# Ordering of the vector engine's closing per-block normalisation in a fused two-layer gated graph network with decayed neighbour aggregation

A Trainium2 kernel in raw Bass, reviewed for correctness before it was run.

## The reference

~~~python
import numpy as np
import jax
import jax.numpy as jnp
def _softmax(x, axis=-1):
    return jax.nn.softmax(x, axis=axis)
def _gelu(x):
    return jax.nn.gelu(x, approximate=True)
def _silu(x):
    return jax.nn.silu(x)
def _sigmoid(x):
    return jax.nn.sigmoid(x)
def _layernorm(x, axis=-1, eps=1e-5):
    m = jnp.mean(x, axis=axis, keepdims=True)
    v = jnp.var(x, axis=axis, keepdims=True)
    return (x - m) / jnp.sqrt(v + eps)
def _scatter_add(tgt, idx, src, axis=0):
    return tgt.at[idx].add(src)
def _segment_sum(src, seg, n):
    return jax.ops.segment_sum(src, seg, n)
kernel_name = 'mk_adj_resnorm_d2_adj_64_ac3c1c'
def setup_inputs(seed: int = 0):
    np.random.seed(seed)
    _w = jnp.asarray
    def _rec_inputs():
        import jax
        import jax.numpy as jnp
        _gk = jax.random.key(seed)
        x = 0.0002141 + 1 * jax.random.normal(jax.random.fold_in(_gk, 1), (4096, 64), jnp.float32)
        _w = (1.0 + jnp.arange(4096, dtype=jnp.float32)) ** -0.5
        _w = _w / _w.mean()
        _pij = jnp.clip(0.000976562 * _w[:, None] * _w[None, :], 0.0, 1.0)
        _a = jax.random.uniform(jax.random.fold_in(_gk, 2), (4096, 4096)) < _pij
        _a = jnp.logical_or(_a, jnp.eye(4096, dtype=bool))
        _af = _a.astype(jnp.float32)
        _af = _af * jax.random.uniform(jax.random.fold_in(_gk, 3), (4096, 4096), jnp.float32, 0.05, 1)
        adj = _af
        return x, adj
    x, adj = _rec_inputs()
    def _L0_gnn_setup():
        import jax, jax.numpy as jnp
        import numpy as np
        N, D = (12288, 64)
        def _ggc(x, adj, W, wih, whh, bih, bhh):
            m = adj @ (x @ W)
            gi = m @ wih.T + bih
            gh = x @ whh.T + bhh
            i_r, i_z, i_n = jnp.split(gi, 3, axis=-1)
            h_r, h_z, h_n = jnp.split(gh, 3, axis=-1)
            r = jax.nn.sigmoid(i_r + h_r)
            z = jax.nn.sigmoid(i_z + h_z)
            n = jnp.tanh(i_n + r * h_n)
            return (1.0 - z) * n + z * x
        key = jax.random.key(seed)
        ks = jax.random.split(key, 8)
        s = 1.0 / np.sqrt(D)
        return {'x': jax.random.normal(ks[0], (N, D), jnp.float32), 'adj': jax.random.uniform(ks[1], (N, N), jnp.float32), 'W1': jax.random.normal(ks[2], (D, D), jnp.float32) * s, 'wih1': jax.random.normal(ks[3], (3 * D, D), jnp.float32) * s, 'whh1': jax.random.normal(ks[4], (3 * D, D), jnp.float32) * s, 'bih1': jnp.zeros((3 * D,), jnp.float32), 'bhh1': jnp.zeros((3 * D,), jnp.float32), 'W2': jax.random.normal(ks[5], (D, D), jnp.float32) * s, 'wih2': jax.random.normal(ks[6], (3 * D, D), jnp.float32) * s, 'whh2': jax.random.normal(ks[7], (3 * D, D), jnp.float32) * s, 'bih2': jnp.zeros((3 * D,), jnp.float32), 'bhh2': jnp.zeros((3 * D,), jnp.float32)}
    _L0_gnn_all = _L0_gnn_setup()
    _L0_gnn_in = {k: v for k, v in _L0_gnn_all.items() if k in ('W1', 'wih1', 'whh1', 'bih1', 'bhh1', 'W2', 'wih2', 'whh2', 'bih2', 'bhh2', )}
    del _L0_gnn_all
    def _L1_gnn_setup():
        import jax, jax.numpy as jnp
        import numpy as np
        N, D_IN, D_OUT = (8192, 64, 64)
        MAX_NEIGH = 100
        DECAY = 0.5
        key = jax.random.key(seed)
        k1, k2, k3, k4 = jax.random.split(key, 4)
        stdv = 1.0 / np.sqrt(D_OUT)
        inputs = {'input': jax.random.normal(k1, (N, D_IN), dtype=jnp.float32), 'adj': jax.random.randint(k2, (N, N), 0, 2).astype(jnp.float32), 'weight': jax.random.uniform(k3, (D_IN, D_OUT), minval=-stdv, maxval=stdv, dtype=jnp.float32), 'bias': jax.random.uniform(k4, (D_OUT,), minval=-stdv, maxval=stdv, dtype=jnp.float32)}
        return inputs
    _L1_gnn_all = _L1_gnn_setup()
    _L1_gnn_in = {k: v for k, v in _L1_gnn_all.items() if k in ('weight', 'bias', )}
    del _L1_gnn_all
    return {
        "x": x,
        "adj": adj,
        "L0_gnn_W1": _L0_gnn_in["W1"],
        "L0_gnn_wih1": _L0_gnn_in["wih1"],
        "L0_gnn_whh1": _L0_gnn_in["whh1"],
        "L0_gnn_bih1": _L0_gnn_in["bih1"],
        "L0_gnn_bhh1": _L0_gnn_in["bhh1"],
        "L0_gnn_W2": _L0_gnn_in["W2"],
        "L0_gnn_wih2": _L0_gnn_in["wih2"],
        "L0_gnn_whh2": _L0_gnn_in["whh2"],
        "L0_gnn_bih2": _L0_gnn_in["bih2"],
        "L0_gnn_bhh2": _L0_gnn_in["bhh2"],
        "L1_gnn_weight": _L1_gnn_in["weight"],
        "L1_gnn_bias": _L1_gnn_in["bias"],
    }
def reference(x, adj, L0_gnn_W1, L0_gnn_wih1, L0_gnn_whh1, L0_gnn_bih1, L0_gnn_bhh1, L0_gnn_W2, L0_gnn_wih2, L0_gnn_whh2, L0_gnn_bih2, L0_gnn_bhh2, L1_gnn_weight, L1_gnn_bias):
    import jax
    import jax.numpy as jnp
    def _L0_gnn_ref(x, adj, W1, wih1, whh1, bih1, bhh1, W2, wih2, whh2, bih2, bhh2):
        import jax, jax.numpy as jnp
        import numpy as np
        N, D = (12288, 64)
        def _ggc(x, adj, W, wih, whh, bih, bhh):
            m = adj @ (x @ W)
            gi = m @ wih.T + bih
            gh = x @ whh.T + bhh
            i_r, i_z, i_n = jnp.split(gi, 3, axis=-1)
            h_r, h_z, h_n = jnp.split(gh, 3, axis=-1)
            r = jax.nn.sigmoid(i_r + h_r)
            z = jax.nn.sigmoid(i_z + h_z)
            n = jnp.tanh(i_n + r * h_n)
            return (1.0 - z) * n + z * x
        h = jax.nn.relu(_ggc(x, adj, W1, wih1, whh1, bih1, bhh1))
        return jax.nn.relu(_ggc(h, adj, W2, wih2, whh2, bih2, bhh2))
    def _L1_gnn_ref(input, adj, weight, bias):
        import jax, jax.numpy as jnp
        import numpy as np
        N, D_IN, D_OUT = (8192, 64, 64)
        MAX_NEIGH = 100
        DECAY = 0.5
        support = input @ weight
        mask = (adj != 0).astype(support.dtype)
        rank = jnp.cumsum(mask, axis=1)
        deg = rank[:, -1:]
        k = jnp.minimum(deg, float(MAX_NEIGH))
        pos = rank - (deg - k)
        w = mask * jnp.where(pos > 0, DECAY ** (k - pos), 0.0)
        out = w @ support + bias
        return out
    x = _layernorm(x + _L0_gnn_ref(x, adj, L0_gnn_W1, L0_gnn_wih1, L0_gnn_whh1, L0_gnn_bih1, L0_gnn_bhh1, L0_gnn_W2, L0_gnn_wih2, L0_gnn_whh2, L0_gnn_bih2, L0_gnn_bhh2), axis=-1)
    x = _layernorm(x + _L1_gnn_ref(x, adj, L1_gnn_weight, L1_gnn_bias), axis=-1)
    return x
_drawn_inputs = setup_inputs
def setup_inputs(seed=0):
    import zlib
    import numpy as np
    out = dict(_drawn_inputs(seed))
    spreads = {'L0_gnn_bih1': (0.0, 0.391),
     'L0_gnn_bhh1': (0.0, 0.636),
     'L0_gnn_bih2': (0.0, 0.1),
     'L0_gnn_bhh2': (0.0, 0.377)}
    factors = {}
    for name, (base, spread) in spreads.items():
        noise = np.random.default_rng([zlib.crc32(name.encode()), seed]).standard_normal(out[name].shape)
        drawn = base * np.exp(spread * noise) if base else spread * noise
        out[name] = jnp.asarray(drawn.astype(out[name].dtype))
    for name, factor in factors.items():
        out[name] = (out[name] * factor).astype(out[name].dtype)
    return out
~~~

## The kernel before

This version failed with a data race:

~~~text
RaceCondition: Single-core race (core 0)
WRITE(y) without proper synchronization with prior op READ(y) which is DVE instruction #644, but this WRITE is only synchronized with DVE instructions through #643.
Prior Instruction I-2847 : DVE TensorTensor wait:S[rstd_made]>=9 out=[dt.float32@o_n_set:[[512, 128], [1, 256]]] in=[dt.float32@y_set:[[256, 128], [1, 256]], dt.float32@stat_set+16:[[20, 128], [1, 4], [0, 64]]] op=AluOpType.mult  update:S[o_made]++1
Current Instruction I-2852 : DVE TensorTensor wait:S[x1b_made]>=8 out=[dt.float32@y_set:[[256, 128], [1, 256]]] in=[dt.float32@bank2_set:[[512, 128], [1, 256]], dt.float32@s_in_set+256:[[2048, 128], [1, 256]]] op=AluOpType.add  update:S[y_made]++1
~~~

~~~python
from contextlib import ExitStack
import concourse.bass as bass
from concourse import mybir
F32 = mybir.dt.float32
BF16 = mybir.dt.bfloat16
F16 = mybir.dt.float16
U8 = mybir.dt.uint8
U16 = mybir.dt.uint16
I32 = mybir.dt.int32
ALU = mybir.AluOpType
ACT = mybir.ActivationFunctionType
AX_X = mybir.AxisListType.X
P = 128
N = 4096
D = 64
CW = 512
NCH = N // CW
KT = CW // P
NT = N // P
NP = NT // 2
PW = 2 * CW
SLOTS = 8
RING = 4
NEIGH = 100
BIG = 128
CODE_SHIFT = 27
EXP_ONE = 1 << 23
EPS = 1e-5
RSUMS = 2 * (NP - 1)
Q_GATES, Q_SIG, Q_T, Q_TANH, Q_H, Q_RELU = 1, 1, 2, 3, 4, 5
Q_NODE, Q_NODE_OUT = 6, 7
Q_X1T, Q_SUP, Q_SPLIT = 9, 10, 10
BLOCKS_LAG1 = {12: 0, 13: 1, 14: 2, 15: 3}
BLOCKS_LAG2 = {0: 4, 2: 5, 3: 6, 4: 7}
def build(nc, adj_t, x_t, x, w1, w2, wih1_t, whh1_t, wih2_t, whh2_t, bih1, bhh1, bih2, bhh2,
          weight_t, bias, out, h_dram):
    with ExitStack() as ctx:
        def sb(name, shape, dt):
            return ctx.enter_context(nc.sbuf_tensor(name, shape, dt))
        def sem(name):
            return ctx.enter_context(nc.semaphore(name))
        codes = sb("codes", [P, NCH * NT * CW], U8)
        x_t_sb = codes[0:D, (NCH - 1) * NT * CW:].bitcast(F32)
        stream = sb("stream", [P, SLOTS, PW], F32)
        s_in = sb("s_in", [P, NT * D], F32)
        x1b = s_in
        s_mid = sb("s_mid", [P, NT * D], F32)
        shared = sb("shared", [P, NCH * CW], F32)
        out_acc = shared[:, :]
        masks = shared[:, 0:RING * CW].bitcast(BF16)
        rsums = shared[:, RING * CW:2 * RING * CW].bitcast(BF16)
        wexp = sb("wexp", [P, 2, KT * CW], BF16)
        mx = sb("mx", [P, CW], F32)
        m_high_t = sb("m_high_t", [P, CW], F32)
        m_high = m_high_t[0:D, :]
        t_n = m_high_t[D:P, :]
        rz = sb("rz", [P, CW], F32)
        x1_t_n = sb("x1_t_n", [P, CW], F32)
        x1_t = x1_t_n[0:D, :]
        n_g = x1_t_n[D:P, :]
        h_c = sb("h_c", [P, CW], F32)
        x_n = sb("x_n", [P, KT, D], F32)
        y = sb("y", [P, KT, D], F32)
        sq = sb("sq", [P, KT, D], F32)
        x1 = sb("x1", [P, KT, D], F32)
        o_n = sb("o_n", [P, 2, KT, D], F32)
        stat = sb("stat", [P, 5, KT], F32)
        mhalf = sb("mhalf", [P, KT], F32)
        sup = sb("sup", [P, KT, 2, D], F16)
        w_rz = [sb(f"w_rz{i}", [P, P], F32) for i in range(2)]
        w_n = [sb(f"w_n{i}", [P, P], F32) for i in range(2)]
        w12 = sb("w12", [P, D], F32)
        b_i = sb("b_i", [P, 2], F32)
        b_h = sb("b_h", [P, 2], F32)
        b_rz = sb("b_rz", [P, 2], F32)
        b_n = sb("b_n", [P, 2], F32)
        w_t = sb("w_t", [P, D], F32)
        w_max = sb("w_max", [P, 4], F32)
        diag_s = sb("diag_s", [P, D], F32)
        unscale = sb("unscale", [P, D], F32)
        w_s = sb("w_s", [D, D], F32)
        bias_b = sb("bias_b", [P, KT, D], F32)
        ident = sb("ident", [P, P], F32)
        ident2 = sb("ident2", [P, D], F32)
        tri = sb("tri", [P, P], BF16)
        ones = sb("ones", [P, P], BF16)
        code_bias = sb("code_bias", [P, 1], F32)
        bank = [ctx.enter_context(nc.psum_tensor(f"bank{i}", [P, CW], F32)) for i in range(4)]
        m_acc, rz_ps, n_ps, node_ps = bank
        wide = [ctx.enter_context(nc.psum_tensor(f"wide{i}", [P, PW], F32)) for i in range(2)]
        cnt = wide
        out_ps = [wide[0][:, 0:CW], wide[1][:, 0:CW]]
        x_loaded = sem("x_loaded")
        consts_loaded = sem("consts_loaded")
        adj_in = [sem(f"adj_in{i}") for i in range(SLOTS)]
        pair_used = sem("pair_used")
        mask_made = sem("mask_made")
        rsum_made = sem("rsum_made")
        cnt_done = sem("cnt_done")
        codes_made = sem("codes_made")
        xw_done = sem("xw_done")
        xw_copied = sem("xw_copied")
        high_copied = sem("high_copied")
        low_copied = sem("low_copied")
        m_ready = sem("m_ready")
        state_in = sem("state_in")
        gates_done = sem("gates_done")
        rz_made = sem("rz_made")
        t_made = sem("t_made")
        n_made = sem("n_made")
        d_made = sem("d_made")
        h_made = sem("h_made")
        h_stored = sem("h_stored")
        node_done = sem("node_done")
        s_mid_made = sem("s_mid_made")
        x_n_in = sem("x_n_in")
        y_made = sem("y_made")
        stats = sem("stats")
        var_made = sem("var_made")
        rstd_made = sem("rstd_made")
        x1_made = sem("x1_made")
        x1b_made = sem("x1b_made")
        x1t_done = sem("x1t_done")
        x1t_copied = sem("x1t_copied")
        sup_done = sem("sup_done")
        sup_high = sem("sup_high")
        sup_made = sem("sup_made")
        wexp_made = sem("wexp_made")
        block_done = sem("block_done")
        acc_zeroed = sem("acc_zeroed")
        acc_added = sem("acc_added")
        turned = sem("turned")
        o_made = sem("o_made")
        out_stored = sem("out_stored")
        set_pool = sem("set_pool")
        set_dve = sem("set_dve")
        scale_made = sem("scale_made")
        set_pe = sem("set_pe")
        w_s_made = sem("w_s_made")
        SET_POOL = 10
        block = ctx.enter_context(nc.Block())
        @block.sync
        def _(sp):
            def slot_free(freed, with_mask):
                sp.wait_ge(pair_used, freed)
                if with_mask:
                    sp.wait_ge(mask_made, freed)
            def load(q, src):
                sp.dma_start(stream[:, q % SLOTS, :], src).then_inc(adj_in[q % SLOTS], 16)
            def state(g, src):
                if g is not None:
                    sp.wait_ge(d_made, g)
                sp.dma_start(mx[D:P, :], src).then_inc(state_in, 16)
            def pass1(ic, first):
                for q in range(NP):
                    if not first or q >= SLOTS:
                        slot_free(ic * NP + q - SLOTS + 1, True)
                    if q == NP - 1:
                        state(None if first else 3 * ic - 2, x_t[:, bass.ts(ic, CW)])
                    load(q, adj_t[ic, NP - 1 - q])
            def pass2(ic, first):
                for q in range(NP):
                    slot_free((NCH + ic) * NP + q - SLOTS + 1, first and q < SLOTS)
                    if q == NP - 1:
                        sp.wait_ge(h_stored, 16 * (ic + 1))
                        state(3 * (NCH + ic) - 2, h_dram[:, bass.ts(ic, CW)])
                        if not first:
                            sp.wait_ge(y_made, ic)
                        sp.dma_start(x_n[:, :, :], x[ic]).then_inc(x_n_in, 16)
                    load(q, adj_t[ic, q])
            pass1(0, True)
            with sp.Fori(1, NCH) as ic:
                pass1(ic, False)
            pass2(0, True)
            with sp.Fori(1, NCH) as ic:
                pass2(ic, False)
            for b in range(NCH):
                sp.wait_ge(o_made, b + 1)
                sp.dma_start(out[b], o_n[:, b % 2, :, :]).then_inc(out_stored, 16)
            sp.wait_ge(out_stored, 16 * NCH)
            sp.wait_ge(h_stored, 16 * NCH)
        @block.tensor
        def _(pe):
            pe.wait_ge(x_loaded, 32)
            targets = [rz_ps[:, :], n_ps[:, :], node_ps[:, :], cnt[0][:, 0:CW], cnt[0][:, CW:PW],
                       cnt[1][:, 0:CW], cnt[1][:, CW:PW]]
            for u in range(NCH):
                c = NCH - 1 - u
                if u == 7:
                    pe.wait_ge(xw_copied, 1)
                for k in range(KT):
                    last = nc.tensor.matmul(targets[u % 7][:, k * D:(k + 1) * D],
                                            x_t_sb[:, (c * KT + k) * P:(c * KT + k + 1) * P],
                                            w12[0:D, :], start=True, stop=True)
                last.then_inc(xw_done, 1)
            def product(ic, q, pair, s, npass):
                if q % SLOTS == q:
                    pe.wait_ge(adj_in[q % SLOTS], 16 * ((ic + npass * NCH) * (NP // SLOTS) + 1))
                else:
                    pe.wait_ge(adj_in[q % SLOTS], 16 * ((ic + npass * NCH) * (NP // SLOTS) + 2))
                for u in range(2):
                    t = 2 * pair + u
                    last = nc.tensor.matmul(m_acc[D * u:D * (u + 1), :], s[:, t * D:(t + 1) * D],
                                            stream[:, q % SLOTS, u * CW:(u + 1) * CW],
                                            start=(q == 0), stop=(q == NP - 1))
                last.then_inc(pair_used, 1)
            def counts(ic, q, early):
                pe.wait_ge(mask_made, ic * NP + q + 1)
                if not early:
                    pe.wait_ge(codes_made, ic * NP + q - 1)
                r = q % RING
                m = [masks[:, r * PW + u * CW:r * PW + (u + 1) * CW] for u in range(2)]
                s = [rsums[:, r * PW + u * CW:r * PW + (u + 1) * CW] for u in range(2)]
                c = cnt[q % 2]
                nc.tensor.matmul(c[:, CW:PW], tri[:, :], m[1], start=True, stop=(q == 0))
                nc.tensor.matmul(c[:, 0:CW], tri[:, :], m[0], start=True, stop=False)
                if q == 0:
                    nc.tensor.matmul(c[:, 0:CW], ones[:, :], m[1], start=False, stop=True)\
                        .then_inc(cnt_done, 1)
                    return
                pe.wait_ge(rsum_made, ic * RSUMS + 2 * q)
                nc.tensor.matmul(c[:, CW:PW], ones[:, :], s[1], start=False, stop=True)
                nc.tensor.matmul(c[:, 0:CW], ones[:, :], s[0], start=False, stop=True)\
                    .then_inc(cnt_done, 1)
            def gates(g, layer, first):
                pe.wait_ge(m_ready, g + 1)
                pe.wait_ge(state_in, 16 * (g + 1))
                if not first:
                    pe.wait_ge(h_made, g)
                nc.tensor.matmul(rz_ps[:, :], w_rz[layer][:, :], mx[:, :], start=True, stop=True)
                nc.tensor.matmul(n_ps[:, :], w_n[layer][:, :], mx[:, :], start=True, stop=True)\
                    .then_inc(gates_done, 1)
            def node(g, layer, first, freed):
                pe.wait_ge(h_made, g + 1)
                if not first:
                    pe.wait_ge(*freed)
                rhs = (w12, ident2)[layer][D:P, :]
                for k in range(KT):
                    last = nc.tensor.matmul(node_ps[:, k * D:(k + 1) * D],
                                            h_c[D:P, k * P:(k + 1) * P], rhs, start=True, stop=True)
                last.then_inc(node_done, 1)
            def x1_turn(c):
                pe.wait_ge(x1_made, c + 1)
                for k in range(KT):
                    last = nc.tensor.matmul(node_ps[0:D, k * P:(k + 1) * P], x1[:, k, :],
                                            ident[:, :], start=True, stop=True)
                last.then_inc(x1t_done, 1)
            def support(c):
                pe.wait_ge(x1t_copied, c + 1)
                for k in range(KT):
                    last = nc.tensor.matmul(node_ps[:, k * D:(k + 1) * D],
                                            x1_t[:, k * P:(k + 1) * P], w_s[:, :],
                                            start=True, stop=True)
                last.then_inc(sup_done, 1)
            def product_block(c, b, early=False):
                if b == 0:
                    pe.wait_ge(sup_made, c + 1)
                pe.wait_ge(wexp_made, c * NCH + b + 1)
                if not early:
                    pe.wait_ge(acc_added, c * NCH + b - 1)
                for k in range(KT):
                    last = nc.tensor.matmul(out_ps[b % 2], sup[:, k, :, :],
                                            wexp[:, b % 2, k * CW:(k + 1) * CW],
                                            start=(k == 0), stop=(k == KT - 1))
                last.then_inc(block_done, 1)
            def m_acc_free(g):
                pe.wait_ge(high_copied, g)
                pe.wait_ge(low_copied, g)
            def pass1(ic, first, second=False):
                for q in range(NP):
                    if q > 0:
                        product(ic, q, NP - 1 - q, s_in, 0)
                        counts(ic, q - 1, first and q < 3)
                    elif first:
                        product(ic, q, NP - 1 - q, s_in, 0)
                    else:
                        counts(ic - 1, NP - 1, False)
                        m_acc_free(ic)
                        product(ic, q, NP - 1 - q, s_in, 0)
                    if not first:
                        if q == Q_GATES:
                            gates(ic - 1, 0, second)
                        if q == Q_NODE:
                            node(ic - 1, 0, second, (s_mid_made, ic - 1))
            pe.wait_ge(scale_made, 1)
            pe.wait_ge(xw_copied, 3)
            nc.tensor.matmul(node_ps[0:D, 0:D], w_t[0:D, :], diag_s[0:D, :], start=True, stop=True)\
                .then_inc(set_pe, 1)
            pe.wait_ge(xw_copied, NCH)
            pe.wait_ge(set_pool, SET_POOL)
            pass1(0, True)
            pe.wait_ge(w_s_made, 1)
            pass1(1, False, True)
            with pe.Fori(2, NCH) as ic:
                pass1(ic, False)
            def pass2(ic, deferred):
                for q in range(NP):
                    if q == 0:
                        if deferred == 0:
                            counts(NCH - 1, NP - 1, False)
                        m_acc_free(NCH + ic)
                    if deferred == 0 and q == 0:
                        pe.wait_ge(s_mid_made, NCH - 1)
                    if deferred == 0 and q == NP - KT // 2:
                        pe.wait_ge(s_mid_made, NCH)
                    product(ic, q, q, s_mid, 1)
                    if q == Q_GATES:
                        gates(NCH + ic - 1, 1 if deferred else 0, False)
                    if q == Q_NODE:
                        if deferred == 0:
                            node(NCH - 1, 0, False, (s_mid_made, NCH - 1))
                        else:
                            node(NCH + ic - 1, 1, deferred == 1, (sup_made, ic - 1))
                    if deferred:
                        if q == Q_X1T:
                            x1_turn(ic - 1)
                        if q == Q_SUP:
                            support(ic - 1)
                        if q in BLOCKS_LAG1:
                            product_block(ic - 1, BLOCKS_LAG1[q], deferred == 1 and BLOCKS_LAG1[q] < 2)
                    if deferred == 2 and q in BLOCKS_LAG2:
                        product_block(ic - 2, BLOCKS_LAG2[q])
            pass2(0, 0)
            pe.wait_ge(s_mid_made, NCH)
            pass2(1, 1)
            with pe.Fori(2, NCH) as ic:
                pass2(ic, 2)
            gates(2 * NCH - 1, 1, False)
            for b in sorted(BLOCKS_LAG2.values()):
                product_block(NCH - 2, b)
            node(2 * NCH - 1, 1, False, (sup_made, NCH - 1))
            x1_turn(NCH - 1)
            support(NCH - 1)
            def turn(b):
                pe.wait_ge(acc_added, (NCH - 1) * NCH + b + 1)
                if b >= 2:
                    pe.wait_ge(y_made, NCH + b - 1)
                for k in range(KT):
                    last = nc.tensor.matmul((rz_ps, n_ps)[b % 2][:, k * D:(k + 1) * D],
                                            out_acc[:, b * CW + k * P:b * CW + (k + 1) * P],
                                            unscale[:, :], start=True, stop=True)
                last.then_inc(turned, 1)
            for b in range(NCH):
                product_block(NCH - 1, b)
                if b > 0:
                    turn(b - 1)
            turn(NCH - 1)
        @block.scalar
        def _(act):
            act.dma_start(x_t_sb, x_t).then_inc(x_loaded, 16)
            act.dma_start(w12[0:D, :], w1).then_inc(x_loaded, 16)
            act.dma_start(w12[D:P, :], w2).then_inc(consts_loaded, 16)
            for half in range(2):
                act.dma_start(w_t[half * D:(half + 1) * D, :], weight_t).then_inc(consts_loaded, 16)
            act.wait_ge(set_pool, 2)
            for i, (wih, whh, bi, bh) in enumerate(((wih1_t, whh1_t, bih1, bhh1),
                                                    (wih2_t, whh2_t, bih2, bhh2))):
                act.dma_start(w_rz[i][0:D, :], wih[:, 0:P]).then_inc(consts_loaded, 16)
                act.dma_start(w_rz[i][D:P, :], whh[:, 0:P]).then_inc(consts_loaded, 16)
                act.dma_start(w_n[i][0:D, D:P], wih[:, P:3 * D]).then_inc(consts_loaded, 16)
                act.dma_start(w_n[i][D:P, 0:D], whh[:, P:3 * D]).then_inc(consts_loaded, 16)
                act.dma_start(b_i[:, i:i + 1], bi[0:P, :]).then_inc(consts_loaded, 16)
                act.dma_start(b_h[:, i:i + 1], bh[0:P, :]).then_inc(consts_loaded, 16)
                act.dma_start(b_n[0:D, i:i + 1], bh[P:3 * D, :]).then_inc(consts_loaded, 16)
                act.dma_start(b_n[D:P, i:i + 1], bi[P:3 * D, :]).then_inc(consts_loaded, 16)
            act.dma_start(bias_b[:, :, :], bias).then_inc(consts_loaded, 16)
            def code(ic, q):
                act.wait_ge(cnt_done, ic * NP + q + 1)
                at = (NP - 1 - q) * PW
                nc.scalar.activation(codes[:, bass.ds(ic * (NT * CW) + at, PW)], cnt[q % 2][:, :],
                                     ACT.Relu, bias=code_bias[:, :]).then_inc(codes_made, 1)
            def high(g, first):
                act.wait_ge(pair_used, (g + 1) * NP)
                if not first:
                    act.wait_ge(m_ready, g)
                nc.scalar.activation(m_high, m_acc[D:P, :], ACT.Copy).then_inc(high_copied, 1)
            def sigmoids(g, layer, first):
                act.wait_ge(gates_done, g + 1)
                if not first:
                    act.wait_ge(d_made, 3 * g)
                nc.scalar.activation(rz[:, :], rz_ps[:, :], ACT.Sigmoid,
                                     bias=b_rz[:, layer:layer + 1]).then_inc(rz_made, 1)
            def tanh(g, layer):
                act.wait_ge(t_made, 2 * (g + 1))
                nc.scalar.activation(n_g, t_n, ACT.Tanh,
                                     bias=b_n[D:P, layer:layer + 1]).then_inc(n_made, 1)
            def relu(g, first, stored=None, store_to=None):
                act.wait_ge(d_made, 3 * (g + 1))
                if not first:
                    act.wait_ge(node_done, g)
                if stored is not None:
                    act.wait_ge(h_stored, stored)
                nc.scalar.activation(h_c[D:P, :], t_n, ACT.Relu).then_inc(h_made, 1)
                if store_to is not None:
                    act.wait_ge(h_made, g + 1)
                    act.dma_start(store_to, h_c[D:P, :]).then_inc(h_stored, 16)
            def x1_turned(c):
                act.wait_ge(x1t_done, c + 1)
                nc.scalar.activation(x1_t, node_ps[0:D, :], ACT.Copy).then_inc(x1t_copied, 1)
            def split_high(c, first):
                act.wait_ge(sup_done, c + 1)
                if not first:
                    act.wait_ge(block_done, c * NCH)
                nc.scalar.activation(sup[:, :, 0, :],
                                     node_ps[:, 0:KT * D].rearrange("p (k d) -> p k d", d=D),
                                     ACT.Copy).then_inc(sup_high, 1)
            def expand(c, b, early=False):
                if not early:
                    act.wait_ge(block_done, c * NCH + b - 1)
                at = b * NT * CW
                nc.scalar.activation(wexp[:, b % 2, :].bitcast(U16),
                                     codes[:, bass.ds(c * (KT * CW) + at, KT * CW)], ACT.Copy,
                                     scale=float(P)).then_inc(wexp_made, 1)
            act.wait_ge(set_pool, SET_POOL)
            act.wait_ge(set_dve, 4)
            def pass1(ic, first, second=False):
                for q in range(NP):
                    if not first and q == 0:
                        high(ic - 1, second)
                        code(ic - 1, NP - 1)
                    if q > 0:
                        code(ic, q - 1)
                    if not first:
                        if q == Q_SIG:
                            sigmoids(ic - 1, 0, second)
                        if q == Q_TANH:
                            tanh(ic - 1, 0)
                        if q == Q_RELU:
                            relu(ic - 1, second, None if second else 16 * (ic - 1),
                                 h_dram[:, bass.ts(ic - 1, CW)])
            pass1(0, True)
            pass1(1, False, True)
            with act.Fori(2, NCH) as ic:
                pass1(ic, False)
            def pass2(ic, deferred):
                g = NCH + ic - 1
                layer = 1 if deferred else 0
                ahead1 = {q - 1: b for q, b in BLOCKS_LAG1.items()}
                ahead2 = {q - 1: b for q, b in BLOCKS_LAG2.items() if q}
                for q in range(NP):
                    if q == 0:
                        high(g, False)
                        if deferred == 0:
                            code(NCH - 1, NP - 1)
                        if deferred == 2:
                            expand(ic - 2, BLOCKS_LAG2[0])
                    if q == Q_SIG:
                        sigmoids(g, layer, False)
                    if q == Q_TANH:
                        tanh(g, layer)
                    if q == Q_RELU:
                        if deferred == 0:
                            relu(g, False, 16 * (NCH - 1), h_dram[:, bass.ts(NCH - 1, CW)])
                        else:
                            relu(g, False, 16 * NCH if deferred == 1 else None)
                    if deferred:
                        if q == Q_X1T:
                            x1_turned(ic - 1)
                        if q == Q_SPLIT:
                            split_high(ic - 1, deferred == 1)
                        if q in ahead1:
                            expand(ic - 1, ahead1[q], deferred == 1 and ahead1[q] < 2)
                    if deferred == 2 and q in ahead2:
                        expand(ic - 2, ahead2[q])
            pass2(0, 0)
            pass2(1, 1)
            with act.Fori(2, NCH) as ic:
                pass2(ic, 2)
            g = 2 * NCH - 1
            high(g, False)
            expand(NCH - 2, 4)
            sigmoids(g, 1, False)
            expand(NCH - 2, 5)
            tanh(g, 1)
            expand(NCH - 2, 6)
            relu(g, False)
            expand(NCH - 2, 7)
            x1_turned(NCH - 1)
            split_high(NCH - 1, False)
            for b in range(NCH):
                expand(NCH - 1, b)
        @block.gpsimd
        def _(pool):
            for i in range(2):
                nc.gpsimd.memset(w_n[i][:, :], 0.0).then_inc(set_pool, 1)
            nc.gpsimd.memset(ident[:, :], 0.0).then_inc(set_pool, 1)
            nc.gpsimd.memset(tri[:, :], -1.0).then_inc(set_pool, 1)
            nc.gpsimd.memset(ones[:, :], -1.0).then_inc(set_pool, 1)
            nc.gpsimd.memset(code_bias[:, :], float(NEIGH - BIG)).then_inc(set_pool, 1)
            nc.gpsimd.memset(mhalf[:, :], -0.5).then_inc(set_pool, 1)
            pool.wait_ge(set_pool, 7)
            nc.gpsimd.affine_select(out=ident[:, :], in_=ident[:, :], compare_op=ALU.not_equal,
                                    fill=1.0, base=0, pattern=[[-1, P]],
                                    channel_multiplier=1).then_inc(set_pool, 1)
            nc.gpsimd.affine_select(out=tri[:, :], in_=tri[:, :], compare_op=ALU.is_gt, fill=0.0,
                                    base=0, pattern=[[-1, P]], channel_multiplier=1)\
                .then_inc(set_pool, 1)
            pool.wait_ge(set_pool, 9)
            nc.gpsimd.affine_select(out=tri[:, :], in_=tri[:, :], compare_op=ALU.not_equal,
                                    fill=float(BIG), base=0, pattern=[[-1, P]],
                                    channel_multiplier=1).then_inc(set_pool, SET_POOL - 9)
            pool.wait_ge(cnt_done, NCH * NP)
            pool.wait_ge(rsum_made, NCH * RSUMS)
            nc.gpsimd.memset(out_acc, 0.0).then_inc(acc_zeroed, 1)
            def rstd(c):
                pool.wait_ge(var_made, c + 1)
                nc.gpsimd.tensor_tensor(stat[:, 4, :], stat[:, 3, :], mhalf[:, :], ALU.pow)\
                    .then_inc(rstd_made, 1)
            def add_bias(c):
                pool.wait_ge(x1_made, c + 1)
                nc.gpsimd.tensor_tensor(
                    x1b[:, bass.ts(c, KT * D)].rearrange("p (k d) -> p k d", d=D),
                    x1[:, :, :], bias_b[:, :, :], ALU.add).then_inc(x1b_made, 1)
            pool.wait_ge(pair_used, NCH * NP)
            with pool.Fori(0, NCH) as c:
                rstd(c)
                add_bias(c)
            for b in range(NCH):
                rstd(NCH + b)
        @block.vector
        def _(dve):
            def xw_copy(u):
                c = NCH - 1 - u
                dve.wait_ge(xw_done, u + 1)
                src = [rz_ps[:, 0:KT * D], n_ps[:, 0:KT * D], node_ps[:, 0:KT * D],
                       cnt[0][:, 0:KT * D], cnt[0][:, CW:CW + KT * D],
                       cnt[1][:, 0:KT * D], cnt[1][:, CW:CW + KT * D]][u % 7]
                nc.vector.tensor_copy(s_in[:, c * KT * D:(c + 1) * KT * D], src)\
                    .then_inc(xw_copied, 1)
            for u in range(NCH):
                xw_copy(u)
            dve.wait_ge(consts_loaded, 16 * 20)
            nc.vector.tensor_reduce(w_max[:, 0:1], w_t[:, :], AX_X, ALU.max,
                                    apply_absolute_value=True).then_inc(set_dve, 1)
            dve.wait_ge(set_dve, 1)
            nc.vector.tensor_scalar(w_max[:, 1:2], w_max[:, 0:1], 2.0 ** -100, None, ALU.max)\
                .then_inc(set_dve, 1)
            dve.wait_ge(set_dve, 2)
            nc.vector.tensor_scalar(w_max[:, 2:3].bitcast(I32), w_max[:, 1:2].bitcast(I32),
                                    0x7F800000, None, ALU.bitwise_and).then_inc(set_dve, 1)
            nc.vector.tensor_tensor(b_rz[:, :], b_i[:, :], b_h[:, :], ALU.add).then_inc(set_dve, 1)
            dve.wait_ge(set_dve, 3)
            nc.vector.tensor_scalar(w_max[:, 3:4].bitcast(I32), w_max[:, 2:3].bitcast(I32), -1.0,
                                    254.0 * EXP_ONE, ALU.mult, ALU.add).then_inc(set_dve, 1)
            dve.wait_ge(set_pool, SET_POOL)
            nc.vector.tensor_copy(ident2[0:D, :], ident[0:D, 0:D]).then_inc(set_dve, 1)
            nc.vector.tensor_copy(ident2[D:P, :], ident[D:P, D:P]).then_inc(set_dve, 1)
            dve.wait_ge(set_dve, 7)
            nc.vector.tensor_scalar(diag_s[:, :], ident2[:, :], w_max[:, 3:4], 2.0 ** 8,
                                    ALU.mult, ALU.mult).then_inc(scale_made, 1)
            nc.vector.tensor_scalar(unscale[:, :], ident2[:, :], w_max[:, 2:3],
                                    2.0 ** (CODE_SHIFT - 8), ALU.mult, ALU.mult).then_inc(set_dve, 1)
            def mask_and_sums(ic, q, early):
                r, g = q % RING, ic * NP + q
                if q < SLOTS:
                    dve.wait_ge(adj_in[q], 16 * (ic * (NP // SLOTS) + 1))
                else:
                    dve.wait_ge(adj_in[q - SLOTS], 16 * (ic * (NP // SLOTS) + 2))
                if not early:
                    dve.wait_ge(cnt_done, g - RING + 1)
                nc.vector.tensor_scalar(masks[:, r * PW:(r + 1) * PW], stream[:, q % SLOTS, :],
                                        0.0, None, ALU.not_equal).then_inc(mask_made, 1)
                if q == 0:
                    return
                b = (q - 1) % RING
                m_before = [masks[:, b * PW + u * CW:b * PW + (u + 1) * CW] for u in range(2)]
                s_before = rsums[:, b * PW:b * PW + CW] if q > 1 else m_before[1]
                s = [rsums[:, r * PW + u * CW:r * PW + (u + 1) * CW] for u in range(2)]
                if q > 1:
                    dve.wait_ge(rsum_made, ic * RSUMS + 2 * (q - 1))
                else:
                    dve.wait_ge(mask_made, g)
                nc.vector.tensor_tensor(s[1], s_before, m_before[0], ALU.add).then_inc(rsum_made, 1)
                dve.wait_ge(rsum_made, ic * RSUMS + 2 * q - 1)
                dve.wait_ge(mask_made, g + 1)
                nc.vector.tensor_tensor(s[0], s[1], masks[:, r * PW + CW:(r + 1) * PW], ALU.add)\
                    .then_inc(rsum_made, 1)
            def low(g, first):
                dve.wait_ge(pair_used, (g + 1) * NP)
                if not first:
                    dve.wait_ge(gates_done, g)
                nc.vector.tensor_copy(mx[0:D, :], m_acc[0:D, :]).then_inc(low_copied, 1)
            def add_halves(g):
                dve.wait_ge(low_copied, g + 1)
                dve.wait_ge(high_copied, g + 1)
                nc.vector.tensor_tensor(mx[0:D, :], mx[0:D, :], m_high, ALU.add)\
                    .then_inc(m_ready, 1)
            def n_input(g, layer, first):
                dve.wait_ge(rz_made, g + 1)
                if not first:
                    dve.wait_ge(h_made, g)
                nc.vector.scalar_tensor_tensor(t_n, n_ps[0:D, :], b_n[0:D, layer:layer + 1],
                                               rz[0:D, :], ALU.add, ALU.mult).then_inc(t_made, 1)
                dve.wait_ge(t_made, 2 * g + 1)
                nc.vector.tensor_tensor(t_n, t_n, n_ps[D:P, :], ALU.add)\
                    .then_inc(t_made, 1)
            def new_h(g):
                dve.wait_ge(n_made, g + 1)
                nc.vector.tensor_tensor(t_n, mx[D:P, :], n_g, ALU.subtract)\
                    .then_inc(d_made, 1)
                dve.wait_ge(d_made, 3 * g + 1)
                nc.vector.tensor_tensor(t_n, t_n, rz[D:P, :], ALU.mult)\
                    .then_inc(d_made, 1)
                dve.wait_ge(d_made, 3 * g + 2)
                nc.vector.tensor_tensor(t_n, t_n, n_g, ALU.add)\
                    .then_inc(d_made, 1)
            def to_s_mid(c):
                dve.wait_ge(node_done, c + 1)
                nc.vector.tensor_copy(s_mid[:, bass.ts(c, KT * D)], node_ps[:, 0:KT * D])\
                    .then_inc(s_mid_made, 1)
            def pass1(ic, first, second=False):
                for q in range(NP):
                    if not first and q == 0:
                        low(ic - 1, second)
                    mask_and_sums(ic, q, first and q < RING)
                    if not first:
                        if q == 0:
                            add_halves(ic - 1)
                        if q == Q_T:
                            n_input(ic - 1, 0, second)
                        if q == Q_H:
                            new_h(ic - 1)
                        if q == Q_NODE_OUT:
                            to_s_mid(ic - 1)
            dve.wait_ge(set_pe, 1)
            nc.vector.tensor_copy(w_s[:, :], node_ps[0:D, 0:D]).then_inc(w_s_made, 1)
            pass1(0, True)
            pass1(1, False, True)
            with dve.Fori(2, NCH) as ic:
                pass1(ic, False)
            def norm(n, into, free):
                nc.vector.tensor_reduce(stat[:, 0, :], y[:, :, :], AX_X, ALU.add).then_inc(stats, 1)
                dve.wait_ge(stats, 5 * n + 1)
                nc.vector.tensor_scalar(stat[:, 1, :], stat[:, 0, :], -1.0 / D, None, ALU.mult)\
                    .then_inc(stats, 1)
                dve.wait_ge(stats, 5 * n + 2)
                nc.vector.tensor_tensor(y[:, :, :], y[:, :, :],
                                        stat[:, 1, :].unsqueeze(2).to_broadcast([P, KT, D]),
                                        ALU.add).then_inc(stats, 1)
                dve.wait_ge(stats, 5 * n + 3)
                nc.vector.tensor_tensor(sq[:, :, :], y[:, :, :], y[:, :, :], ALU.mult)\
                    .then_inc(stats, 1)
                dve.wait_ge(stats, 5 * n + 4)
                nc.vector.tensor_reduce(stat[:, 2, :], sq[:, :, :], AX_X, ALU.add).then_inc(stats, 1)
                dve.wait_ge(stats, 5 * n + 5)
                nc.vector.tensor_scalar(stat[:, 3, :], stat[:, 2, :], 1.0 / D, EPS,
                                        ALU.mult, ALU.add).then_inc(var_made, 1)
                dve.wait_ge(rstd_made, n + 1)
                if free is not None:
                    dve.wait_ge(*free)
                return nc.vector.tensor_tensor(into, y[:, :, :],
                                               stat[:, 4, :].unsqueeze(2).to_broadcast([P, KT, D]),
                                               ALU.mult)
            def norm1(c, first):
                dve.wait_ge(node_done, NCH + c + 1)
                dve.wait_ge(x_n_in, 16 * (c + 1))
                nc.vector.tensor_tensor(y[:, :, :],
                                        node_ps[:, 0:KT * D].rearrange("p (k d) -> p k d", d=D),
                                        x_n[:, :, :], ALU.add).then_inc(y_made, 1)
                dve.wait_ge(y_made, c + 1)
                if not first:
                    dve.wait_ge(x1t_done, c)
                norm(c, x1[:, :, :], None if first else (x1b_made, c)).then_inc(x1_made, 1)
            def split_low(c):
                dve.wait_ge(sup_high, c + 1)
                nc.vector.tensor_tensor(sup[:, :, 1, :],
                                        node_ps[:, 0:KT * D].rearrange("p (k d) -> p k d", d=D),
                                        sup[:, :, 0, :], ALU.subtract).then_inc(sup_made, 1)
            def accumulate(c, b):
                dve.wait_ge(block_done, c * NCH + b + 1)
                at = out_acc[:, b * CW:(b + 1) * CW]
                nc.vector.tensor_tensor(at, out_ps[b % 2], at, ALU.add).then_inc(acc_added, 1)
            def pass2(ic, deferred):
                g = NCH + ic - 1
                layer = 1 if deferred else 0
                for q in range(NP):
                    if q == 0:
                        low(g, False)
                        add_halves(g)
                    if q == Q_T:
                        n_input(g, layer, False)
                    if q == Q_H:
                        new_h(g)
                    if q == Q_NODE_OUT:
                        if deferred:
                            norm1(ic - 1, deferred == 1)
                        else:
                            to_s_mid(NCH - 1)
                    if deferred and q == Q_SPLIT:
                        split_low(ic - 1)
                    if deferred == 2 and q in BLOCKS_LAG2:
                        accumulate(ic - 2, BLOCKS_LAG2[q])
                    if deferred and q in BLOCKS_LAG1:
                        if deferred == 1 and BLOCKS_LAG1[q] == 0:
                            dve.wait_ge(acc_zeroed, 1)
                        accumulate(ic - 1, BLOCKS_LAG1[q])
            pass2(0, 0)
            pass2(1, 1)
            with dve.Fori(2, NCH) as ic:
                pass2(ic, 2)
            g = 2 * NCH - 1
            low(g, False)
            add_halves(g)
            accumulate(NCH - 2, 4)
            n_input(g, 1, False)
            accumulate(NCH - 2, 5)
            new_h(g)
            accumulate(NCH - 2, 6)
            accumulate(NCH - 2, 7)
            norm1(NCH - 1, False)
            split_low(NCH - 1)
            def finish(b):
                dve.wait_ge(turned, b + 1)
                dve.wait_ge(x1b_made, NCH)
                nc.vector.tensor_tensor(
                    y[:, :, :], (rz_ps, n_ps)[b % 2][:, 0:KT * D].rearrange("p (k d) -> p k d", d=D),
                    x1b[:, b * KT * D:(b + 1) * KT * D].rearrange("p (k d) -> p k d", d=D),
                    ALU.add).then_inc(y_made, 1)
                dve.wait_ge(y_made, NCH + b + 1)
                norm(NCH + b, o_n[:, b % 2, :, :], None if b < 2 else (out_stored, 16 * (b - 1)))\
                    .then_inc(o_made, 1)
            for b in range(NCH):
                accumulate(NCH - 1, b)
                if b > 0:
                    finish(b - 1)
            finish(NCH - 1)
def kernel(x, adj, L0_gnn_W1, L0_gnn_wih1, L0_gnn_whh1, L0_gnn_bih1, L0_gnn_bhh1, L0_gnn_W2,
           L0_gnn_wih2, L0_gnn_whh2, L0_gnn_bih2, L0_gnn_bhh2, L1_gnn_weight, L1_gnn_bias):
    import numpy as np
    import concourse.bacc as bacc
    from concourse.bass_utils import run_bass_kernel_spmd
    adj_t = np.ascontiguousarray(
        np.asarray(adj).reshape(NCH, CW, NP, 2, P).transpose(0, 2, 4, 3, 1)).reshape(NCH, NP, P, PW)
    arrays = {
        "adj_t": adj_t,
        "x_t": np.ascontiguousarray(np.asarray(x).T),
        "x": np.ascontiguousarray(x),
        "w1": np.ascontiguousarray(L0_gnn_W1),
        "w2": np.ascontiguousarray(L0_gnn_W2),
        "wih1_t": np.ascontiguousarray(np.asarray(L0_gnn_wih1).T),
        "whh1_t": np.ascontiguousarray(np.asarray(L0_gnn_whh1).T),
        "wih2_t": np.ascontiguousarray(np.asarray(L0_gnn_wih2).T),
        "whh2_t": np.ascontiguousarray(np.asarray(L0_gnn_whh2).T),
        "bih1": np.ascontiguousarray(L0_gnn_bih1).reshape(3 * D, 1),
        "bhh1": np.ascontiguousarray(L0_gnn_bhh1).reshape(3 * D, 1),
        "bih2": np.ascontiguousarray(L0_gnn_bih2).reshape(3 * D, 1),
        "bhh2": np.ascontiguousarray(L0_gnn_bhh2).reshape(3 * D, 1),
        "weight_t": np.ascontiguousarray(np.asarray(L1_gnn_weight).T),
        "bias": np.ascontiguousarray(L1_gnn_bias).reshape(1, D),
    }
    nc = bacc.Bacc("TRN2", target_bir_lowering=False, num_devices=1, dynamic_dma_scratch_size=1024)
    aps = {name: nc.dram_tensor(f"in_{name}", a.shape, mybir.dt.from_np(a.dtype),
                                kind="ExternalInput").ap() for name, a in arrays.items()}
    out = nc.dram_tensor("out_nodes", (N, D), F32, kind="ExternalOutput").ap()
    h_dram = nc.dram_tensor("h_dram", (D, N), F32, kind="Internal").ap()
    aps["x"] = aps["x"].rearrange("(c k p) d -> c p k d", k=KT, p=P)
    aps["bias"] = aps["bias"].unsqueeze(1).to_broadcast([P, KT, D])
    build(nc, out=out.rearrange("(c k p) d -> c p k d", k=KT, p=P), h_dram=h_dram, **aps)
    r = run_bass_kernel_spmd(nc, [{f"in_{name}": a for name, a in arrays.items()}], core_ids=[0])
    return r.results[0]["out_nodes"]
~~~

## The change

The kernel keeps the graph's rank codes on chip, runs two gated graph layers over a streamed adjacency, and aggregates with power-of-two weights. A final add and layer norm follow for each block of 512 nodes. The change makes each `finish(b)` after the first wait on `o_made` before it overwrites `y`. The previous block's closing multiply, which still reads `y`, must therefore have completed. The outputs stay double-buffered in `o_n`, so stores overlap the next block's normalisation.

~~~diff
--- before.py
+++ after.py
@@ -711,8 +711,10 @@
             split_low(NCH - 1)
             def finish(b):
                 dve.wait_ge(turned, b + 1)
                 dve.wait_ge(x1b_made, NCH)
+                if b > 0:
+                    dve.wait_ge(o_made, b)
                 nc.vector.tensor_tensor(
                     y[:, :, :], (rz_ps, n_ps)[b % 2][:, 0:KT * D].rearrange("p (k d) -> p k d", d=D),
                     x1b[:, b * KT * D:(b + 1) * KT * D].rearrange("p (k d) -> p k d", d=D),
                     ALU.add).then_inc(y_made, 1)
~~~

## The check

The check is the build for the chip, then a run in the instruction-level simulator with its race detector on. The run must end, and the outputs must be finite and agree with the reference within bounds. The ways it can end:

A. it passes
B. a data race: two accesses to the same memory (SBUF, PSUM or DRAM) that nothing orders, a PSUM bank conflict among them
C. a semaphore race: a wait that different increments can meet, or an increment or clear that is not ordered with a wait and can change what the wait sees
D. deadlock or hang: instructions wait on each other for ever, whether the build finds the cycle, the simulator stops, or the run times out
E. NaN or inf turns up in an output or on the way
F. wrong values: finite, but they differ from the reference by more than the check allows
G. a read of memory that was never written or still holds another tile's data, or an access out of bounds
H. the build refuses the kernel: no space, an operand or instruction that the hardware rules do not allow, or a check of the builder such as low-precision accumulation
I. the chip stops the program with an error

## The review, before the run

**The reported race on `y`.** The closing multiply of `finish(b-1)` reads `y` and increments `o_made` to b. The new `dve.wait_ge(o_made, b)` stands before the add that writes `y`, so the read is ordered. For b = 0 the last reader is the multiply of `norm1(NCH - 1)`. It increments `x1_made`; Pool's `add_bias` waits for that and raises `x1b_made`, and `finish(0)` waits `x1b_made >= NCH`. Closed.

**Deadlock.** `o_made` reaches b at the end of `finish(b-1)`, earlier in the same queue. No cycle is added.

**`stat` and `sq` in the tail.** Each step waits on `stats` from 5n+1 to 5n+5. Pool's write of `stat[:, 4, :]` for the next block waits on `var_made`. That increment now follows the `o_made` wait, so the previous multiply has finished reading. `stat[:, 3, :]` is protected by `rstd_made`. Safe.

**PSUM in the tail.**
- `turn(b)` reuses `rz_ps` or `n_ps` after `pe.wait_ge(y_made, NCH + b - 1)`, which is exactly the add of `finish(b-2)`.
- `product_block` reuses `out_ps[b % 2]` after `acc_added` covers block b-2.
- `expand` reuses `wexp[b % 2]` after `block_done` covers block b-2.

Safe.

**Loads.** Each stream slot has its own `adj_in` semaphore, with one load in flight. `state_in`, `x_n_in` and `h_stored` also have at most one DMA in flight. `consts_loaded` has 20 DMAs and a single wait for all 320. Safe.

**`o_n` and `out_stored`.** This is the place that deserves the least trust. The sync engine issues `out[b]` after `o_made >= b + 1`, and nothing makes it wait for the previous store. The reuse wait is `(out_stored, 16 * (b - 1))`.

With b = 2, store 0 is issued after `o_made >= 1` and store 1 after `o_made >= 2`. `finish(1)` has no `out_stored` wait, so nothing orders store 0's completion before store 1's issue. Both add 16 to the same semaphore. The vector engine then waits for 16 before overwriting `o_n[:, 0]`. Store 1's increments, or a mixture, can meet that wait while store 0 still reads the buffer.

With b = 3 the wait is 32. Store 0 is known to be complete, while stores 1 and 2 may both be open. The pattern repeats up to b = 7.

Sharing a queue does not close this. The Trainium skill, "DMA: Bandwidth & Descriptors", says completion is not FIFO per issuing engine, and that two in-flight DMAs on one semaphore make an intermediate wait ambiguous. It prescribes one semaphore per in-flight slot, as `adj_in` has and `out_stored` lacks.

The earlier run stopped at `finish(1)`, before the first such wait, so it says nothing about this. The open question is whether the detector assumes order within a DMA queue. If it does, the tail is clean.

**Numerics.**
- `tri` gives 128 on the diagonal and -1 for later positions. With bias -28 the code is 100 minus the later neighbours, clipped at 0.
- Multiplying the code by 128 writes it as a bf16 exponent, 2^(code-127), so the weight is 2^-27 · 0.5^after.
- `unscale` restores 2^(27-8) and the weight exponent.
- The scaled support is at most 8 · 8 · 512 = 32768, inside f16.
- The high and low halves are added back through the stacked identity `ident2`.
- The gate layout agrees with the reference: `n_ps` rows 0-63 are the hidden term, and rows 64-127 the input term.

**Initialisation.** `w_n` is zeroed before its partial loads, `out_acc` before its first accumulation, and all code blocks are written before `expand`. No unwritten read was found.

**Build.** The change adds one kind of wait and no memory or new operand form.

Chances: A 0.36, B 0.07, C 0.47, D 0.02, E 0.01, F 0.04, G 0.01, H 0.01, I 0.01.

Forecast: C

## The result

The version failed with a semaphore race.

~~~text
SemaphoreRace: DVE (I-2888) waits for semaphore $148 out_stored >= 16, which can be met by SP (I-449) (incremented it to 16) and also by SP (I-451) (incremented it to 32): on hardware the wait may pass after either.
~~~

## The repair

A later version passed the same check. Against the failing version:

~~~diff
--- before.py
+++ after.py
@@ -131,7 +131,7 @@
         acc_added = sem("acc_added")
         turned = sem("turned")
         o_made = sem("o_made")
-        out_stored = sem("out_stored")
+        out_stored = [sem(f"out_stored{i}") for i in range(2)]
         set_pool = sem("set_pool")
         set_dve = sem("set_dve")
         scale_made = sem("scale_made")
@@ -176,8 +176,9 @@
                 pass2(ic, False)
             for b in range(NCH):
                 sp.wait_ge(o_made, b + 1)
-                sp.dma_start(out[b], o_n[:, b % 2, :, :]).then_inc(out_stored, 16)
-            sp.wait_ge(out_stored, 16 * NCH)
+                sp.dma_start(out[b], o_n[:, b % 2, :, :]).then_inc(out_stored[b % 2], 16)
+            for i in range(2):
+                sp.wait_ge(out_stored[i], 16 * (NCH // 2))
             sp.wait_ge(h_stored, 16 * NCH)
         @block.tensor
         def _(pe):
@@ -719,7 +720,7 @@
                     x1b[:, b * KT * D:(b + 1) * KT * D].rearrange("p (k d) -> p k d", d=D),
                     ALU.add).then_inc(y_made, 1)
                 dve.wait_ge(y_made, NCH + b + 1)
-                norm(NCH + b, o_n[:, b % 2, :, :], None if b < 2 else (out_stored, 16 * (b - 1)))\
+                norm(NCH + b, o_n[:, b % 2, :, :], None if b < 2 else (out_stored[b % 2], 16 * (b // 2)))\
                     .then_inc(o_made, 1)
             for b in range(NCH):
                 accumulate(NCH - 1, b)
~~~

## Why

**The lines at fault.** One semaphore counts all eight closing stores: `sp.dma_start(out[b], o_n[:, b % 2, :, :]).then_inc(out_stored, 16)`. The vector engine reuses a half of `o_n` after `None if b < 2 else (out_stored, 16 * (b - 1))`. The author of that wait needs "store b-2 has finished", but the semaphore only gives a sum over all stores.

**How the message comes about.** Only one trip of `finish` waits for 16: 16 * (b - 1) = 16 gives b = 2. The order of events around it is as follows.

- The multiply of `finish(0)` raises `o_made` to 1, and the sync engine issues store 0.
- `finish(1)` has no `out_stored` wait. Its multiply raises `o_made` to 2, and the sync engine passes `sp.wait_ge(o_made, b + 1)` with b = 1 and issues store 1. It does not wait for store 0 to complete first.
- `finish(2)` reaches its wait for 16 with stores 0 and 1 possibly both open. Each adds 16 to `out_stored`.

Only the closing stores increment `out_stored`, and store 2 is issued after `finish(2)` has passed this wait, so the increments to 16 and to 32 in the message are those of the first two stores. Neither is ordered with the other or with the wait, which is what the tool reports: "on hardware the wait may pass after either".

**The change and this fault.** The line `dve.wait_ge(o_made, b)` did not cause the fault. The older run stopped at an instruction that follows the one waiting `rstd_made >= 9`. That value is n + 1 with n = NCH + 0, so the earlier run stopped on the write to `y` in `finish(1)`, before any `out_stored` wait in `finish`. The added wait settled the race on `y` and let the run reach the next fault.

**The repair.** `out_stored` becomes a list of two, store b increments `out_stored[b % 2]`, and the reuse wait becomes `(out_stored[b % 2], 16 * (b // 2))`. These three edits are the cure.

- At b = 2 the wait is `out_stored[0] >= 16`. Only store 0 can have met it, because store 2 is issued after `o_made >= 3`, which `finish(2)` raises after this same wait.
- In general, before store b there are b // 2 stores of the same parity. All of them must be complete before the multiply that allows store b, so each semaphore has at most one store in flight.

This removes the ambiguity itself and does not merely silence the check. It also keeps both halves of `o_n` in use, so stores still overlap the next block.

The closing waits `sp.wait_ge(out_stored[i], 16 * (NCH // 2))` follow from the split: four stores per parity make 64 each. The old closing wait for 128 was sound, since only all eight stores could reach it. No other line changed, and the later version passed.

**Not settled.** The run stopped at b = 2. By the same arithmetic the waits for b = 3 to 7 were ambiguous too, but no run shows the tool reporting them. No output values of the failing version were compared.

## On a chip

It could do harm: the Trainium skill, "DMA: Bandwidth & Descriptors", says the engines of one DMA post their +1 separately, so 15 engines done with store 0 plus one already done with store 1 make 16 while the last share of store 0 is still reading `o_n[:, 0]`, and the multiply of `finish(2)` could then put block 2's values into block 0's output rows. This rests on that page and the code; no chip run is shown, and the time between the two stores may make it rare.

## The review in hindsight

The forecast was right. The deciding step was "`finish(1)` has no `out_stored` wait, so nothing orders store 0's completion before store 1's issue. Both add 16 to the same semaphore." It compared the unmet need, one named store finished, with what the semaphore counts, and it set `out_stored` against `adj_in`, which already has one semaphore per slot. The repair follows that pattern.

The question it left open, whether order within one queue would satisfy the detector, is answered by the run for this wait: it does not.

Two details are flawed. "Store 0 is known to be complete" for b = 3 contradicts the review's own case b = 2: a wait for 16 that a mixture can meet does not prove store 0 complete, and the wait for 32 can likewise be met by a mixture of stores 0 to 2. And "Store 1's increments, or a mixture" is too wide for the chip. Both stores have 128 partitions outermost and so use all 16 engines, and an engine's increment for store 1 lands only after its earlier writes. Sixteen increments from store 1 therefore imply store 0 is done, and only the mixture is harmful.

## What to carry to other kernels

When stores from a double buffer share one completion semaphore, ask of each reuse wait whether a later store can be issued before it has passed, with nothing that orders the earlier store's completion before that issue; if so, an intermediate multiple of 16 does not name a store. Give each buffer half its own semaphore and count only the stores of that half, and check that no later store of that half can be issued before the reuse wait has passed. After a fix for one reported race, read on to the waits that the stopped run never reached.
